# A change to a kernel

A Trainium2 kernel in raw Bass. Each change is traced through the code before it is run; then its result is given, and at the end why.

## The inputs

From the reference program:

~~~python
kernel_name = 'mk_recurrent_d2_jaxref_r8_4f5700'
~~~

The reference program's inputs, by name, type and shape:

~~~text
L0_attn_x: float32 [16, 256, 128]
L0_attn_Wq: float32 [128, 512]
L0_attn_Wk: float32 [128, 512]
L0_attn_Wv: float32 [128, 128]
L0_attn_Wg: float32 [128, 128]
L0_attn_Wgk1: float32 [128, 16]
L0_attn_Wgk2: float32 [16, 512]
L0_attn_bgk2: float32 [512]
L0_attn_Wo: float32 [128, 128]
L0_attn_gnw: float32 [32]
L0_ffn_Wg: float32 [8, 128]
L0_ffn_W1: float32 [8, 512, 128]
L0_ffn_b1: float32 [8, 512]
L0_ffn_Wo: float32 [128, 256]
L0_ffn_bo: float32 [128]
L1_attn_w_qkv: float32 [128, 384]
L1_attn_w_proj: float32 [128, 128]
L1_ffn_router_w: float32 [16, 128]
L1_ffn_router_bias: float32 [16]
L1_ffn_bank_mag: float32 [16, 128, 256]
L1_ffn_bank_freq: float32 [16, 128, 256]
L1_ffn_bank_phase: float32 [16, 256]
L1_ffn_bank_down: float32 [16, 256, 128]
L1_ffn_norm_w: float32 [128]
~~~

## The kernel

This version passes the check below. Parts that the changes do not touch are left out, as marked.

~~~python
import concourse.bass as bass
from concourse import mybir
from contextlib import ExitStack
F32 = mybir.dt.float32
BF16 = mybir.dt.bfloat16
I32 = mybir.dt.int32
ACT = mybir.ActivationFunctionType
ALU = mybir.AluOpType
AX = mybir.AxisListType.X
BLOCKED = "blocked"
NT = 32
NB = 16
NG = 8
E0, E1 = 8, 16
G0, G1 = 18, 20
TWO_PI = 6.2831845
INV2PI = 0.15915494309189535
MAGIC = 12582912.0
SETS = {"exp_and_others": (ACT.Exp, ACT.Tanh), "natural_log_exp_and_others": (ACT.Exp, ACT.Ln), "silu_and_others": (ACT.Tanh, ACT.Sin)}
TABLED = (ACT.Exp, ACT.Tanh, ACT.Ln, ACT.Sin)
class Tok:
    def __init__(self, sem=None, val=None, at=0.0):
        self.sem, self.val, self.at, self.used, self.queued = sem, val, at, False, False
class Op:
    def __init__(self, e, ws, f, tok, inc, us, more, func, stream, n):
        self.e, self.ws, self.f, self.tok, self.inc, self.us, self.more = e, ws, f, tok, inc, us, more
        self.func, self.stream, self.n, self.below = func, stream, n, 0.0
class Queues:
    ENG = ("pe", "act", "dve", "pool", "sp")
    def __init__(self, nc, ctx):
        self.sem = {e: ctx.enter_context(nc.semaphore(f"done_{e}")) for e in self.ENG}
        self.ops = []
        self.q = {e: [] for e in self.ENG}
        self.rings = {}
        self.clock = {e: 0.0 for e in self.ENG}
        self.latest, self.stream = 0.0, -1
        self.nc, self.ctx = nc, ctx
    def _flat(self, waits):
        ws = []
        for w in waits:
            ws += w if isinstance(w, (list, tuple)) else [w]
        return ws
    def _add(self, e, ws, f, tok, inc, us, more, func=None):
        begin = max([self.clock[e]] + [w.at + 0.15 for w in ws])
        self.clock[e] = begin + us
        tok.at = begin + us + more
        self.latest = max(self.latest, tok.at)
        self.ops.append(Op(e, ws, f, tok, inc, us, more, func, self.stream, len(self.ops)))
        return tok
    def op(self, e, f, *waits, us=0.2, func=None):
        return self._add(e, self._flat(waits), f, Tok(self.sem[e]), 1, us, 0.1 if e == "pe" else 0.0, func)
    def dma(self, e, f, ring, n, *waits, us=0.6, more=2.0):
        r = self.rings.setdefault(ring, [[], 0])
        if len(r[0]) < n:
            r[0].append([self.ctx.enter_context(self.nc.semaphore(f"dma_{ring}{len(r[0])}")), None])
        slot = r[0][r[1] % n]
        r[1] += 1
        ws = self._flat(([slot[1]] if slot[1] else [],) + waits)
        t = Tok(slot[0], (slot[1].val if slot[1] else 0) + 16)
        slot[1] = t
        return self._add(e, ws, f, t, 16, us, more)
    def order(self):
        of = {id(o.tok): o for o in self.ops}
        before, last = {}, {}
        for o in self.ops:
            before[o.n] = last.get((o.e, o.stream))
            last[o.e, o.stream] = o
        for o in reversed(self.ops):
            o.below += o.us + o.more
            for w in o.ws:
                p = of[id(w)]
                p.below = max(p.below, o.below + 0.15)
            p = before[o.n]
            if p:
                p.below = max(p.below, o.below - p.more)
        left = {e: [o for o in self.ops if o.e == e] for e in self.ENG}
        clock = {e: 0.0 for e in self.ENG}
        table = None
        best = {e: None for e in self.ENG}
        stale = set(self.ENG)
        waiting = {}
        for o in self.ops:
            for w in o.ws:
                waiting.setdefault(id(w), set()).add(o.e)
        look = 200
        slack = 0.3
        while True:
            for e in stale:
                seen, found = set(), None
                for i, o in enumerate(left[e][:look]):
                    if o.stream in seen:
                        continue
                    seen.add(o.stream)
                    if not all(w.queued for w in o.ws):
                        continue
                    at = max([clock[e]] + [w.at + 0.15 for w in o.ws])
                    load = 1.28 if o.func in TABLED and table not in SETS_OF[o.func] else 0.0
                    k = (max(at + load - clock[e] - slack, 0.0), -o.below)
                    if found is None or k < found[0]:
                        found = (k, i, o, at, load)
                best[e] = found
            c = [(f[3], e) for e, f in best.items() if f]
            if not c:
                break
            e = min(c)[1]
            _, i, o, at, load = best[e]
            del left[e][i]
            clock[e] = at + load + o.us
            if load:
                table = SETS_OF[o.func][0]
            o.tok.at = clock[e] + o.more
            o.tok.queued = True
            self.q[e].append(o)
            stale = {e} | waiting.get(id(o.tok), set())
        assert not any(left.values())
        self.end = max(clock.values())
        for e in ("act", "dve", "pool"):
            own = [o for o in self.q[e] if o.inc == 1]
            for a, b in zip(own, own[2:]):
                b.ws = b.ws + [a.tok]
        for o in self.ops:
            for w in o.ws:
                w.used = True
            if o.inc == 16:
                o.tok.used = True
    def count(self):
        for e in self.ENG:
            n = 0
            for o in self.q[e]:
                if o.inc == 1 and o.tok.used:
                    n += 1
                    o.tok.val = n
    def tables(self):
        funcs = [(i, o.func) for i, o in enumerate(self.q["act"]) if o.func in TABLED]
        loads, have = {}, None
        for k, (i, f) in enumerate(funcs):
            if have and f in SETS[have]:
                continue
            def serves(name):
                return next((m for m in range(k, len(funcs)) if funcs[m][1] not in SETS[name]), len(funcs))
            have = loads[i] = max(SETS_OF[f], key=serves)
        return loads
    def write(self, e, eng):
        seen = {}
        loads = self.tables() if e == "act" else {}
        for i, o in enumerate(self.q[e]):
# ... lines 147 to 157 left out
            if o.tok.used:
                ins.then_inc(o.tok.sem, o.inc)
SETS_OF = {f: [n for n, fs in SETS.items() if f in fs] for f in TABLED}
class Bank:
    def __init__(self, t):
        self.t, self.held, self._free = t, False, []
    @property
    def free(self):
        return self._free
    @free.setter
    def free(self, toks):
        self._free, self.held = toks, False
class Buf:
    def __init__(self, ap, free=()):
        self.ap, self.free = ap, list(free)
def build(nc, A, out):
    ctx = ExitStack()
    with ctx:
        Q = Queues(nc, ctx)
        op, dma = Q.op, Q.dma
        words = 53200
        arena = ctx.enter_context(nc.sbuf_tensor("arena", [128, words], F32))
        at = [0]
        def sb(n, dt=F32):
            w = n if dt in (F32, I32) else (n + 1) // 2
            o = at[0]
            at[0] += w
            assert at[0] <= words, at[0]
            v = arena[:, o:o + w]
            return v if dt == F32 else v.bitcast(dt)
        banks = [Bank(ctx.enter_context(nc.psum_tensor(f"bank{i}", [128, 512], F32))) for i in range(8)]
        def take(r=None):
            b = min((b for b in banks if not b.held), key=lambda b: max([w.at for w in b.free], default=0.0))
            b.held = True
            return b
        pe_rate = 1200
        def mm(o, l, r, *w, start=True, stop=True):
            us = max(64, r.free_size()) / pe_rate * (4 if r.dtype == F32 else 1)
            return op("pe", lambda e: e.matmul(o, l, r, start=start, stop=stop, skip_group_check=True), *w, us=us)
        def tr(o, i, ident, *w):
            return op("pe", lambda e: e.transpose(o, i, ident), *w, us=0.055)
        def act(o, i, f, *w, scale=1.0, bias=0.0):
            us = 0.08 + i.free_size() * 0.00083
            if not isinstance(bias, float):
                us += 0.09
            if f == ACT.Copy:
                return op("act", lambda e: e.activation(o, i, f, scale=scale), *w, us=us)
            return op("act", lambda e: e.activation(o, i, f, scale=scale, bias=bias), *w, us=us, func=f)
        def cost(eng, a):
            return 0.07 + a.free_size() * (0.00104 if eng == "dve" else 0.002)
        def tt(o, a, b, f, *w, eng="dve"):
            return op(eng, lambda e: e.tensor_tensor(o, a, b, f), *w, us=cost(eng, o))
        def ts(o, a, s1, s2, f1, f2, *w, eng="dve"):
            if s2 is None:
                return op(eng, lambda e: e.tensor_scalar(o, a, s1, None, f1), *w, us=cost(eng, o))
            return op(eng, lambda e: e.tensor_scalar(o, a, s1, s2, f1, f2), *w, us=cost(eng, o))
        def stt(o, a, s, b, f1, f2, *w):
            return op("dve", lambda e: e.scalar_tensor_tensor(o, a, s, b, f1, f2), *w, us=cost("dve", o))
        def cp(o, i, *w, eng="dve"):
            return op(eng, lambda e: e.tensor_copy(o, i), *w, us=cost(eng, o))
        def red(o, i, f, *w, negate=None):
            if negate:
                return op("dve", lambda e: e.tensor_reduce(o, i, AX, f, negate=True), *w, us=cost("dve", i))
            return op("dve", lambda e: e.tensor_reduce(o, i, AX, f), *w, us=cost("dve", i))
        def power(o, i, n, *w):
            return op("pool", lambda e: e.tensor_tensor(o, i, half[:, 0:n], ALU.pow), *w, t_half, us=0.3 + 0.17 * n)
        def recip(o, i, *w):
            return op("dve", lambda e: e.reciprocal(o, i), *w, us=0.1 + 0.007 * i.free_size())
        def fill(o, v, *w):
            return op("pool", lambda e: e.memset(o, v), *w, us=cost("pool", o))
        def bc(ap, axis, shape):
            return ap.unsqueeze(axis).to_broadcast(shape)
        def load(o, i, *w, us=0.6, more=2.5):
            return dma("sp", lambda e: e.dma_start(o, i), "ld", 24, *w, us=us, more=more)
        x = sb(4096).rearrange("p (t d) -> p t d", t=NT)
        xn = sb(4096).rearrange("p (t d) -> p t d", t=NT)
        xnT = sb(4096)
        s_all = sb(4096).rearrange("p (t d) -> p t d", t=NT)
        o_all = s_all
        cst = sb(128 * 6 + 24 + 64 + 80 + 1)
        ident, tri, ones = cst[:, 0:128], cst[:, 128:256], cst[:, 256:384]
# ... lines 239 to 284 left out
        oT = Buf(sb(512))
        gscr = Buf(sb(512))
        X1 = at[0]
        at[0] = X0
        MF = sb(16384, BF16).rearrange("p (z c) -> p z c", z=2)
        stage1 = [Buf(sb(1024)) for _ in range(2)]
        rsc1 = Buf(arena[:, at[0]:at[0] + 6144])
        DN = sb(4096)
# ... lines 293 to 299 left out
        at[0] = X1
# ... lines 301 to 309 left out
        at[0] = X1
        bufQs = Buf(sb(1024, BF16).rearrange("p (u c) -> p u c", u=2))
        bufKs = Buf(sb(1024, BF16).rearrange("p (u c) -> p u c", u=2))
# ... lines 313 to 315 left out
        PT = [Buf(sb(3072)) for _ in range(2)]
        ry = Buf(sb(32))
        yt = Buf(sb(256))
        yT = Buf(sb(256))
        at[0] = max(Y1, at[0])
        xTb = [Buf(sb(1024, BF16).rearrange("p (z c) -> p z c", z=2)) for _ in range(2)]
        xs = [nc.dram_tensor(f"xs{l}", (G * 512, 128), F32).ap() for l, G in enumerate((G0, G1))]
        ys = [nc.dram_tensor(f"ys{l}", (G * 512, 128), F32).ap() for l, G in enumerate((G0, G1))]
# ... lines 324 to 335 left out
        t_one = [fill(g1T[b].ap[0:32, :], 1.0) for b in range(2)]
# ... lines 337 to 342 left out
        t_ngTb = cp(negTb, negmT_c, t_cst)
        def split(dst, src, st, tok0, n=1024):
            done = []
            for c in range(src.shape[1] // n):
# ... lines 347 to 357 left out
        def weights0():
            tw1.extend((yield from split(W1, A["W1"], stage0, [], 512)))
        zt = [[], []]
        def zeros():
            while len(tw1) < 8:
                yield BLOCKED
            for l, G in enumerate((G0, G1)):
                v = xs[l].rearrange("(p r) d -> p (r d)", p=128)
                n = G * 512
                for o in range(0, n, 1024):
                    m = min(1024, n - o)
                    zt[l].append(dma("sp", lambda e, v=v, o=o, m=m: e.dma_start(v[:, o:o + m], zero[:, 0:m]), "zf", 20, t_zero))
                    yield
# ... lines 371 to 374 left out
        def norm(l, g, ready, free):
# ... lines 376 to 388 left out
            t = power(rs, va, 4, t)
            t = tt(xo, xo, bc(rs, 2, [128, 4, 128]), ALU.mult, t)
            t_n[l][g] = t
            yield
            b = take("B2")
            for k in range(4):
                t2 = tr(b.t[:, 128 * k:128 * k + 128], xn[:, 4 * g + k, :], ident, t, t_cst, b.free)
            t2 = act(xnT[:, 512 * g:512 * g + 512], b.t[:, :], ACT.Copy, t2, free)
            b.free = [t2]
            t_xT[l][g] = t2
            yield
        res, scat, ydone, tab = {}, {}, {}, {}
        def route(l, E, rs_):
            R = rs_.ap
            free = rs_.free
            o = [0]
            def s(n, dt=F32):
                w = n if dt == F32 else (n + 1) // 2
                v = R[:, o[0]:o[0] + w]
                o[0] += w
                return v if dt == F32 else v.bitcast(dt)
            n = NT * E
            L3 = s(n).rearrange("p (t e) -> p t e", e=E)
# ... lines 412 to 425 left out
            O = s(2 * n, BF16)
            Oem = O.rearrange("p (e k t) -> p e k t", e=E, k=2)
            tO = []
            for k in range(2):
# ... lines 430 to 432 left out
                t = red(ix, cand, ALU.max, t)
                t = tt(cand, bc(rev[E], 1, sh), bc(ix, 2, sh), ALU.is_equal, t)
                t2 = cp(Oem[:, :, k, :].rearrange("p e t -> p t e"), cand, t)
                tO.append(t2)
                yield
                if k == 0:
                    if l == 0:
                        cexp = s(n).rearrange("p (t e) -> p t e", e=E)
                        td = tt(cexp, L3, bc(m[0], 2, sh), ALU.subtract, t2)
                        t_e = act(cexp, cexp, ACT.Exp, td)
                    t = stt(L3, cand, -1e30, L3, ALU.mult, ALU.add, t2)
            N = 64 * E
            nh = N // 2
            cu, to, inc = s(N), s(N), s(N)
            for lhs, tl, dst in ((trib, t_trib, cu), (onesb, t_onb, to)):
                for i in range(2):
                    c = take("B2")
                    t = mm(c.t[:, 0:nh], lhs, O[:, nh * i:nh * i + nh], tO, tl, c.free)
                    t = act(dst[:, nh * i:nh * i + nh], c.t[:, 0:nh], ACT.Copy, t)
                    c.free = [t]
            t_to = t
            onesc = s(N)
            t = fill(onesc, 1.0, free)
            yield
            t = op("dve", lambda e: e.tensor_tensor_scan(inc, onesc, to, 0.0, ALU.mult, ALU.add), t, t_to, us=2.2)
            t_ex = tt(inc, inc, to, ALU.subtract, t)
            to3 = to.rearrange("p (e b) -> p e b", e=E)
            ne, nt_, en = s(E), s(E), s(E)
            t = red(ne, to3, ALU.add, t_ex)
            sh2 = [128, E, 64]
            t = tt(to3, bc(ne, 2, sh2), bc(thr, 1, sh2), ALU.is_gt, t)
            t = red(nt_, to3, ALU.add, t)
            t = op("dve", lambda e: e.tensor_tensor_scan(en, onesc[:, 0:E], nt_, 0.0, ALU.mult, ALU.add), t)
            t_en = t
            t = tt(nt_, en, nt_, ALU.subtract, t)
# ... lines 468 to 523 left out
        def scatter(l):
            while len(zt[l]) < (G0, G1)[l] // 2:
                yield BLOCKED
            toks = []
            for t_ in range(NT):
                for k in range(2):
                    toks.append(dma("pool", lambda e, t_=t_, k=k: e.indirect_dma_start(
                        xs[l][:, :], bass.IndirectOffsetOnAxis(ap=slot_i[l][:, 32 * k + t_:32 * k + t_ + 1], axis=0),
                        xn[:, t_, :], None), "sc", 16, res[l], t_n[l][t_ // 4], zt[l], us=1.05, more=2.5))
                if t_ % 4 == 3:
                    yield
            scat[l] = toks
        s_tok = [[None] * NG, [None] * NG]
        n1, n2 = [0], [0]
        part_of = {}
        def gla1():
            for b in range(NB):
                i2 = b % 2
                while t_xT[0][b // 2] is None or n2[0] < b - 1:
                    yield BLOCKED
                cols = slice(256 * b, 256 * b + 256)
                tx = t_xT[0][b // 2]
                k = take("A1")
                t = mm(k.t[0:16, 0:256], Wgk1, xnT[:, cols], tx, t_gk1, k.free)
                G = g1T[i2]
                t_g1 = act(G.ap[0:16, :], k.t[0:16, 0:256], ACT.Copy, t, t_one, G.free)
                k.free = [t_g1]
                yield
                e, r = bufE, bufR
                for hp in range(2):
                    k = take("A1")
                    for h in range(2):
                        hh = 2 * hp + h
                        t = mm(k.t[:, 256 * h:256 * h + 256], Wgk2[0:17, 128 * hh:128 * hh + 128], G.ap[0:17, :], t_g1, t_gk2, k.free)
                    hs = slice(512 * hp, 512 * hp + 512)
                    t_a = act(e.ap[:, hs], k.t[:, :], ACT.Abs, t, e.free)
# ... lines 560 to 569 left out
                P, N = bufP[i2], bufN
# ... lines 571 to 584 left out
                for hp in range(2):
                    hs = slice(512 * hp, 512 * hp + 512)
                    k = take("A1")
                    for h in range(2):
                        hh = 2 * hp + h
                        t = mm(k.t[:, 256 * h:256 * h + 256], Wk[:, 128 * hh:128 * hh + 128], xnT[:, cols], t_wk, k.free)
                    t_k = tt(ki.ap[:, hs], k.t[:, :], N.ap[:, hs], ALU.mult, t, t_N, ki.free)
                    k.free = [t_k]
                    yield t
                N.free = [t_k]
                v = bufV[i2]
                k = take("A1")
                for u in range(2):
                    t = mm(k.t[:, 256 * u:256 * u + 256], xnT[:, 256 * b + 128 * u:256 * b + 128 * u + 128], Wvg, t_wvg, k.free)
                kv = k.t[:, :].rearrange("p (u z c) -> p u z c", u=2, z=2)
                v3 = v.ap.rearrange("p (u c) -> p u c", u=2)
                t_v = act(v3, kv[:, :, 0, :], ACT.Copy, t, v.free)
                gr = gring[b // 2 % 2]
                gv = gr.ap.rearrange("p (w u c) -> p w u c", w=2, u=2)[:, b % 2]
                t_g = act(gv, kv[:, :, 1, :], ACT.Copy, t, gr.free if b % 2 == 0 else [])
                k.free = [t_g]
                part_of[b] = (t_q, t_k, t_v, t_g)
                n1[0] = b + 1
                yield t
        def gla2():
            for b in range(NB):
                while n1[0] <= b or len(zt[1]) < G1 // 2:
                    yield BLOCKED
                i2 = b % 2
                t_q, t_k, t_v, t_g = part_of[b]
                P, qg, ki, v, AT, kT = bufP[i2], bufQ[i2], bufK[i2], bufV[i2], bufAT, bufKT
                q4 = qg.ap.rearrange("p (h c) -> p h c", h=4)
                k4 = ki.ap.rearrange("p (h c) -> p h c", h=4)
                for u in range(2):
                    us = slice(128 * u, 128 * u + 128)
                    k = take("A2")
                    for h in range(4):
                        t_tr = tr(k.t[:, 128 * h:128 * h + 128], k4[:, h, us], ident, t_k, t_cst, k.free)
                    t_kT = act(kT.ap[:, 512 * u:512 * u + 512], k.t[:, :], ACT.Copy, t_tr, kT.free)
                    k.free = [t_kT]
                    yield t_tr
                for u in range(2):
                    us = slice(128 * u, 128 * u + 128)
                    k = take("A2")
                    for h in range(4):
                        t = mm(k.t[:, 128 * h:128 * h + 128], k4[:, h, us], q4[:, h, us], t_q, t_k, k.free)
                    t_A = tt(AT.ap[:, 512 * u:512 * u + 512].rearrange("p (h c) -> p h c", h=4),
                             k.t[:, :].rearrange("p (h c) -> p h c", h=4), bc(maskA, 1, [128, 4, 128]), ALU.mult, t, AT.free, t_cst)
                    k.free = [t_A]
                    yield t
# ... lines 635 to 643 left out
                S = bufS
# ... lines 645 to 662 left out
                for u in range(2):
                    for h in range(4):
                        oc = slice(128 * u + 32 * h, 128 * u + 32 * h + 32)
                        t = mm(k.t[:, oc], AT.ap[:, 512 * u + 128 * h:512 * u + 128 * h + 128], v.ap[:, 128 * u + 32 * h:128 * u + 32 * h + 32],
                               t_A, t_v, k.free, stop=False)
                        for c in range(2):
                            n = 2 * u + c
                            if n:
                                t = mm(k.t[64 * c:64 * c + 64, oc], q4[:, h, 64 * n:64 * n + 64], S.ap[:, 128 * (n - 1) + 32 * h:128 * (n - 1) + 32 * h + 32],
                                       t_S[n - 1], start=False, stop=True)
                AT.free, v.free, S.free, qg.free = [t], [t], [t], [t]
                t_o = act(o_all[:, 2 * b:2 * b + 2, :], k.t[:, 0:256].rearrange("p (u c) -> p u c", u=2), ACT.Copy, t, *zt)
                k.free = [t_o]
                n2[0] = b + 1
                yield
                if b % 2 == 0:
                    continue
                g = b // 2
                of = o_all[:, 4 * g:4 * g + 4, :].rearrange("p t d -> p (t d)")
                o8 = of.rearrange("p (a c) -> p a c", c=32)
                gr = gring[g % 2]
                s3 = gscr.ap
                ms = ostats[:, 16 * g:16 * g + 16]
                t = act(s3, of, ACT.Square, t_o, gscr.free)
                t = red(ms, s3.rearrange("p (a c) -> p a c", c=32), ALU.add, t)
                t = ts(ms, ms, 1.0 / 32, 1e-5, ALU.mult, ALU.add, t)
                t = power(ms, ms, 16, t)
                te = act(s3, gr.ap, ACT.Tanh, t, t_g, scale=0.5)
                yield
                t = tt(o8, o8, bc(ms, 2, [128, 16, 32]), ALU.mult, t)
                te = stt(s3, s3, 1.0, gr.ap, ALU.add, ALU.mult, te)
                t = tt(of, of, s3, ALU.mult, te, t)
                gscr.free = [t]
                gr.free = [te]
                yield
                k = take("A2")
                for c in range(4):
                    t2 = tr(k.t[:, 128 * c:128 * c + 128], o_all[:, 4 * g + c, :], ident, t, k.free)
                t3 = act(oT.ap, k.t[:, :], ACT.Copy, t2, oT.free)
                k.free = [t3]
                yield
                k = take("A2")
                for c in range(4):
                    t2 = mm(k.t[:, 128 * c:128 * c + 128], oT.ap[:, 128 * c:128 * c + 128], Wo, t3, t_wos, k.free)
                oT.free = [t2]
                t4 = act(of, k.t[:, :], ACT.Copy, t2)
                k.free = [t4]
                s_tok[0][g] = t4
                yield
        up_done = [0, 0]
        h_tok = {}
        def rows(l, g, xsb):
            b = xsb[g % 2]
            src = xs[l][512 * g:512 * g + 512, :].rearrange("(j p) d -> p j d", p=128)
            return dma("sp", lambda e: e.dma_start(b.ap.rearrange("p (j d) -> p j d", j=4), src), "xs", 2, scat[l], b.free)
        def turn(l, g, xsb, ld):
            k = take("B2")
            for j in range(4):
                t = tr(k.t[:, 128 * j:128 * j + 128], xsb[g % 2].ap[:, 128 * j:128 * j + 128], ident, ld, k.free)
            xsb[g % 2].free = [t]
            b = xTb[g % 2]
            t = act(b.ap[:, 0, :], k.t[:, :], ACT.Copy, t, b.free)
            t = tt(b.ap[:, 1, :], k.t[:, :], b.ap[:, 0, :], ALU.subtract, t)
            k.free = [t]
            return t
        def up(l, E, W, g, j, k, *w):
            b = xTb[g % 2]
            c4 = slice(128 * j, 128 * j + 128)
            def f(e):
                v = e.value_load(ei[l][0:1, 4 * g + j:4 * g + j + 1], min_val=0, max_val=E - 1)
                for c in range(4):
                    hi = W[:, 0, bass.DynSlice(v * 512 + 128 * c, 128)]
                    lo = W[:, 1, bass.DynSlice(v * 512 + 128 * c, 128)]
                    o = k.t[:, 128 * c:128 * c + 128]
                    e.matmul(o, hi, b.ap[:, 0, c4], start=True, stop=False, skip_group_check=True)
                    e.matmul(o, hi, b.ap[:, 1, c4], start=False, stop=False, skip_group_check=True)
                    r = e.matmul(o, lo, b.ap[:, 0, c4], start=False, stop=True, skip_group_check=True)
                return r
            return op("pe", f, *w, us=0.9)
        def store(l, g, k, yb, t):
            y = yb[g % 2]
            t = cp(y.ap, k.t[:, :], t, y.free)
            k.free = [t]
            dst = ys[l][512 * g:512 * g + 512, :].rearrange("(j p) d -> p j d", p=128)
            t = dma("sp", lambda e: e.dma_start(dst, y.ap.rearrange("p (j d) -> p j d", j=4)), "ys", 8, t)
            y.free = [t]
            return t
        def ffn0_up():
            while 0 not in scat:
                yield BLOCKED
            while len(tw1) < 8:
# ... lines 754 to 807 left out
        x_tok = [[None] * NG, [None] * NG]
        got_of = {}
        def fetch(l, g):
            sc = cbuf[g % 2]
            Y = sc.ap.rearrange("p (k t d) -> p k t d", k=2, t=4)
            got = []
            for t_ in range(4 * g, 4 * g + 4):
                for k in range(2):
                    got.append(dma("pool", lambda e, t_=t_, k=k: e.indirect_dma_start(
                        Y[:, k, t_ % 4, :], None, ys[l][:, :],
                        bass.IndirectOffsetOnAxis(ap=slot_i[l][:, 32 * k + t_:32 * k + t_ + 1], axis=0)),
                        "ga", 16, ydone[l], sc.free, us=1.05, more=2.5))
            got_of[l, g] = got
        def fetches(l):
            while l not in ydone:
                yield BLOCKED
            if l == 0:
                cbuf[0].free = tab[0]
            for g in range(NG):
                while g >= 2 and x_tok[l][g - 2] is None:
                    yield BLOCKED
                fetch(l, g)
                yield
        def comb(l, g):
# ... lines 832 to 834 left out
            Y = sc.ap.rearrange("p (k t d) -> p k t d", k=2, t=4)
# ... lines 836 to 869 left out
        def mha_init():
            l0y = ydone[0]
            for b in (bufQs, bufKs, *bufQK, *bufQ2, *bufVe, *PT, ry, yt, yT):
                b.free = list(l0y)
            t1 = fill(bufQs.ap, 0.0, l0y)
            t2 = fill(bufKs.ap, 1.0, l0y)
            t3 = [fill(b.ap, 1.0, l0y) for b in bufVe]
            return t1, t2, t3
        def mha1():
            while 0 not in ydone:
                yield BLOCKED
            t_qs0, t_ks0, t_ve = mha_init()
            for b in range(NB):
                while t_xT[1][b // 2] is None or m2[0] < b - 1:
                    yield BLOCKED
                QK = bufQK[b % 2]
                V = bufVe[b % 2]
                for u in range(2):
                    tl = 2 * b + u
                    k = take("A1")
                    t = mm(k.t[:, 0:384], xnT[:, 128 * tl:128 * tl + 128], Wqkv, t_xT[1][b // 2], t_qkv, k.free)
                    pq = k.t[:, 0:128].rearrange("p (h c) -> p h c", h=16)
                    pk = k.t[:, 128:256].rearrange("p (h c) -> p h c", h=16)
                    q = bufQs.ap[:, u, :].rearrange("p (h z c) -> p h z c", h=16, z=4)
                    kk = bufKs.ap[:, u, :].rearrange("p (h y z c) -> p h y z c", h=16, y=2, z=2)
                    sh = [128, 16, 2, 8]
                    t1 = act(q[:, :, 0:2, :], bc(pq, 2, sh), ACT.Copy, t, bufQs.free, t_qs0)
                    t2 = act(kk[:, :, :, 0, :], bc(pk, 2, sh), ACT.Copy, t, bufKs.free, t_ks0)
                    t3 = act(V.ap[:, u, :, 0:8], k.t[:, 256:384].rearrange("p (h c) -> p h c", h=16), ACT.Copy, t, V.free, t_ve)
                    t4 = tt(q[:, :, 2, :], pq, q[:, :, 0, :], ALU.subtract, t1, t3)
                    t5 = tt(kk[:, :, 0, 1, :], pk, kk[:, :, 0, 0, :], ALU.subtract, t2, t3)
                    pv = k.t[:, 256:384].rearrange("p (h c) -> p h c", h=16)
                    t3 = tt(V.ap[:, u, :, 8:16], pv, V.ap[:, u, :, 0:8], ALU.subtract, t3)
                    k.free = [t3]
                    yield
                    k = take("A1")
                    kb = k.t[:, :].bitcast(BF16)
                    for z, src in ((0, bufQs), (1, bufKs)):
                        for g in range(4):
                            t = tr(kb[:, 512 * z + 128 * g:512 * z + 128 * g + 128], src.ap[:, u, 128 * g:128 * g + 128], identb, t4, t5, t_idb, k.free)
                    t6 = cp(QK.ap[:, :, :, 128 * u:128 * u + 128], kb.rearrange("p (z g q) -> p z g q", z=2, g=4), t, QK.free)
                    k.free = [t6]
                    yield
                bufKs.free = [t]
                tm = []
                for u, rnd in ((0, 0), (1, 0), (1, 1)):
                    gs = range(4) if u == 0 else range(2 * rnd, 2 * rnd + 2)
                    w = 128 * (u + 1)
                    for i0 in (0, 2):
                        two = [(i, take("A1")) for i in (i0, i0 + 1)]
                        for n, g in enumerate(gs):
                            for i, k in two:
                                p = slice(32 * i, 32 * i + 24)
                                mm(k.t[:, w * n:w * n + w], QK.ap[p, 0, g, 128 * u:128 * u + 128], QK.ap[p, 1, g, 0:w], t6, k.free,
                                   start=(n == 0), stop=False)
                        for i, k in two:
                            kv = k.t[:, :].rearrange("p (n c) -> p n c", c=w)
                            tp = t = mm(kv[:, :, w - 128:w], identb, bc(negb, 1, [128, len(gs), 128]), t_ngb, start=False)
                            mo = bufQs.ap[:, u, :].rearrange("p (g i c) -> p g i c", g=4, i=4)[:, gs[0]:gs[0] + len(gs), i, 24]
                            t = red(mo, kv, ALU.max, t, negate=True)
                            k.free = [t]
                            tm.append(t)
                        yield tp
                Q2 = bufQ2[b % 2]
                k = take("A1")
                kb = k.t[:, :].bitcast(BF16)
                for u in range(2):
                    for g in range(4):
                        t = tr(kb[:, 256 * g + 128 * u:256 * g + 128 * u + 128], bufQs.ap[:, u, 128 * g:128 * g + 128], identb, tm, k.free)
                t7 = act(Q2.ap, kb.rearrange("p (g q) -> p g q", g=4), ACT.Copy, t, Q2.free)
                k.free = [t7]
                bufQs.free = [t]
                m_of[b] = (t6, t7, t3)
                m1[0] = b + 1
                yield
        pt_of, pv = {}, [0]
        def mha2():
            sc = 8 ** -0.5
            for b in range(NB):
                while m1[0] <= b:
                    yield BLOCKED
                t6, t7, t_v = m_of[b]
                KT, Q2 = bufQK[b % 2].ap[:, 1], bufQ2[b % 2].ap
                for r in range(2):
                    while pv[0] < 2 * b + r - 1:
                        yield BLOCKED
                    B = PT[r]
                    P = (B.ap[:, 0:2048].rearrange("p (i g q) -> p i g q", g=2, i=4),
                         B.ap[:, 2048:3072].rearrange("p (i g q) -> p i g q", g=2, i=4))
                    te = []
                    for kt in range(2):
                        w = 256 - 128 * kt
                        for i0 in (0, 2):
# ... lines 963 to 968 left out
                            for i, k in two:
                                kv = k.t[:, 0:2 * w].rearrange("p (n c) -> p n c", c=w)
                                t = mm(kv[:, :, 0:128], identb, bc(negTb, 1, [128, 2, 128]), t_ngTb, start=False)
                                t2 = act(P[kt][:, i], kv, ACT.Exp, t, B.free, scale=sc)
                                k.free = [t2]
                                te.append(t2)
                            yield t
                    if r == 1:
                        bufQK[b % 2].free = [t]
                        bufQ2[b % 2].free = [t]
                    pt_of[b, r] = te
        def mha3():
            while len(tmf) < 8 or t_xT[1][NG - 1] is None:
                yield BLOCKED
            for z in stage1:
                z.free = z.free + tmf
            for b in range(NB):
                V = bufVe[b % 2]
                for r in range(2):
                    while (b, r) not in pt_of:
                        yield BLOCKED
                    t_v = m_of[b][2]
                    te = pt_of[b, r]
                    B = PT[r]
                    P = (B.ap[:, 0:2048], B.ap[:, 2048:3072])
                    lows = (stage1[r], nscr)
                    L = (stage1[r].ap.bitcast(BF16), nscr.ap.bitcast(BF16))
# ... lines 996 to 1023 left out
                    y4 = yt.ap.rearrange("p (u h c) -> p u h c", u=2, h=16)[:, :, 8 * r:8 * r + 8, :]
                    t1 = recip(r3, ov[:, :, :, 16:17].rearrange("p u h o -> p u (h o)"), t, ry.free if r == 0 else [])
                    t2 = cp(y4, ov[:, :, :, 8:16], t, yt.free if r == 0 else [])
                    t2 = tt(y4, y4, ov[:, :, :, 0:8], ALU.add, t2)
                    ko.free = [t2]
                    t2 = tt(y4, y4, bc(r3, 3, [128, 2, 8, 8]), ALU.mult, t1, t2)
                    yield
                ry.free = [t2]
                m2[0] = b + 1
                k = take("A3")
                for u in range(2):
                    t = tr(k.t[:, 128 * u:128 * u + 128], yt.ap[:, 128 * u:128 * u + 128], ident, t2, k.free)
                yt.free = [t]
                t3 = act(yT.ap, k.t[:, 0:256], ACT.Copy, t, yT.free)
                k.free = [t3]
                yield
                k = take("A3")
                for u in range(2):
                    t = mm(k.t[:, 128 * u:128 * u + 128], yT.ap[:, 128 * u:128 * u + 128], Wproj, t3, t_proj, k.free)
                yT.free = [t]
                t4 = act(s_all[:, 2 * b:2 * b + 2, :].rearrange("p t d -> p (t d)"), k.t[:, 0:256], ACT.Copy, t, x_tok[0][b // 2])
                k.free = [t4]
                if b % 2:
                    s_tok[1][b // 2] = t4
                yield
        tmf, t_dn = [], []
        def weights1():
            while s_tok[0][NG - 1] is None:
                yield BLOCKED
            for b in stage1:
                b.free = [s_tok[0][NG - 1]]
            tmf.extend((yield from split(MF, A["MF"], stage1, [s_tok[0][NG - 1]])))
            while 1 not in tab or t_w[1] is None:
                yield BLOCKED
            t_dn.append(load(DN, A["DN"], rsc1.free))
        up1 = [0, 0]
        def ffn1_up():
# ... lines 1061 to 1072 left out
            for g in range(G1):
                while up1[1] < g - 1:
                    yield BLOCKED
                T, U, R = tb[g % 2], ub[g % 2], rbuf[g % 2]
# ... lines 1077 to 1094 left out
        def ffn1_mid():
            for g in range(G1):
                while up1[0] <= g:
                    yield BLOCKED
                T, U, R = tb[g % 2].ap, ub[g % 2].ap, rbuf[g % 2].ap
# ... lines 1100 to 1124 left out
                    def down(e, k=k, j=j, g=g):
                        v = e.value_load(ei[1][0:1, 4 * g + j:4 * g + j + 1], min_val=0, max_val=E1 - 1)
                        for c in range(2):
                            h0 = 256 * j + 128 * c
                            m = e.matmul(k.t[:, 128 * j:128 * j + 128], tb[g % 2].ap[:, h0:h0 + 128],
                                         DN[:, bass.DynSlice(v * 256 + 128 * c, 128)], start=(c == 0), stop=(c == 1), skip_group_check=True)
                        return m
# ... lines 1132 to 1138 left out
        def first():
            for g in range(NG):
                yield from norm(0, g, [t_x[g]], [])
            yield from route(0, E0, rsc0)
            yield from scatter(0)
        def mid():
            for g in range(NG):
                while x_tok[0][g] is None:
                    yield BLOCKED
                yield from norm(1, g, [x_tok[0][g]], scat[0] + [s_tok[0][g]])
            rsc1.free = [s_tok[0][NG - 1]]
            late["ph"] = load(phe[0:16, :], A["phase"], cbuf[1].free)
            yield from route(1, E1, rsc1)
            cbuf[1].free = tab[1]
            yield from scatter(1)
        def combs(l, odd):
            for g in range(odd, NG, 2):
                yield from comb(l, g)
        def last():
            od = out.rearrange("(t p) d -> p t d", p=128)
            for g in range(NG):
                while x_tok[1][g] is None:
                    yield BLOCKED
                dma("sp", lambda e, g=g: e.dma_start(od[:, 4 * g:4 * g + 4, :], x[:, 4 * g:4 * g + 4, :]), "out", 8, x_tok[1][g])
# ... lines 1163 to 1184 left out
        def prelude():
            yield
            late["wo0"] = load(Wo0, A["Wo0"])
            late["bo"] = load(bo_b, A["bo"])
            late["qkv"] = load(Wqkv, A["Wqkv"])
            late["proj"] = load(Wproj, A["Wproj"])
            late["rb"] = load(rb, A["rb"])
            late["nw"] = load(nw, A["nw"])
# ... lines 1193 to 1196 left out
        rsc0.free = []
# ... lines 1198 to 1203 left out
        def _(eng):
            Q.write("pe", eng)
        @block.scalar
        def _(eng):
            Q.write("act", eng)
        @block.vector
        def _(eng):
            Q.write("dve", eng)
        @block.gpsimd
        def _(eng):
            Q.write("pool", eng)
        @block.sync
        def _(eng):
            Q.write("sp", eng)
            for t in ends:
                eng.wait_ge(t.sem, t.val)
def _layout(v):
    import numpy as np
# ... lines 1222 to 1229 left out
    a["gnw"] = c(np.tile(v["L0_attn_gnw"], 4)[:, None])
# ... lines 1231 to 1252 left out
def kernel(**inputs):
# ... lines 1254 to 1259 left out
    for name, a in _layout({k: np.asarray(z) for k, z in inputs.items()}).items():
        arrays[f"in_{name}"] = a
        aps[name] = nc.dram_tensor(f"in_{name}", a.shape, mb.dt.from_np(a.dtype), kind="ExternalInput").ap()
    out = nc.dram_tensor("out_x", (4096, 128), mb.dt.float32, kind="ExternalOutput").ap()
# ... lines 1264 to 1267 left out
~~~

## The check

Each version is built for the chip and then run in the instruction-level simulator with its race detector on. The run must end, and the outputs must be finite and agree with the reference within bounds. A version can fail by a data race, a semaphore race, a deadlock, NaN or inf, wrong values, a read of memory that it has not written, or a refusal by the build. The simulator fills memory that was never written with NaN and refuses most reads of bytes that still belong to an earlier tile.

## Change 1, to the kernel above

~~~diff
--- before.py
+++ after.py
@@ -25,6 +25,7 @@
     def __init__(self, e, ws, f, tok, inc, us, more, func, stream, n):
         self.e, self.ws, self.f, self.tok, self.inc, self.us, self.more = e, ws, f, tok, inc, us, more
         self.func, self.stream, self.n, self.below = func, stream, n, 0.0
+        self.other = None
 class Queues:
     ENG = ("pe", "act", "dve", "pool", "sp")
     def __init__(self, nc, ctx):
@@ -49,6 +50,10 @@
         return tok
     def op(self, e, f, *waits, us=0.2, func=None):
         return self._add(e, self._flat(waits), f, Tok(self.sem[e]), 1, us, 0.1 if e == "pe" else 0.0, func)
+    def either(self, e, f, us, e2, f2, us2, *waits):
+        t = self.op(e, f, *waits, us=us)
+        self.ops[-1].other = (e2, f2, us2)
+        return t
     def dma(self, e, f, ring, n, *waits, us=0.6, more=2.0):
         r = self.rings.setdefault(ring, [[], 0])
         if len(r[0]) < n:
@@ -73,7 +78,7 @@
             p = before[o.n]
             if p:
                 p.below = max(p.below, o.below - p.more)
-        left = {e: [o for o in self.ops if o.e == e] for e in self.ENG}
+        left = {e: [o for o in self.ops if o.e == e or o.other and o.other[0] == e] for e in self.ENG}
         clock = {e: 0.0 for e in self.ENG}
         table = None
         best = {e: None for e in self.ENG}
@@ -81,7 +86,7 @@
         waiting = {}
         for o in self.ops:
             for w in o.ws:
-                waiting.setdefault(id(w), set()).add(o.e)
+                waiting.setdefault(id(w), set()).update((o.e, o.other[0]) if o.other else (o.e,))
         look = 200
         slack = 0.3
         while True:
@@ -90,7 +95,8 @@
                 for i, o in enumerate(left[e][:look]):
                     if o.stream in seen:
                         continue
-                    seen.add(o.stream)
+                    if not o.other:
+                        seen.add(o.stream)
                     if not all(w.queued for w in o.ws):
                         continue
                     at = max([clock[e]] + [w.at + 0.15 for w in o.ws])
@@ -104,14 +110,29 @@
                 break
             e = min(c)[1]
             _, i, o, at, load = best[e]
-            del left[e][i]
+            stale = {e}
+            if o.other:
+                e2, f2, us2 = o.other
+                here, there = (e, o.e) if e == e2 else (e, e2)
+                us = {o.e: o.us, e2: us2}
+                if max(clock[there], at) + us[there] < at + us[here] - 0.05:
+                    e = there
+                    at = max(clock[there], at)
+                if e == e2:
+                    o.e, o.f, o.us, o.tok.sem = e2, f2, us2, self.sem[e2]
+                for z in (here, there):
+                    left[z].remove(o)
+                    stale.add(z)
+                load = 0.0
+            else:
+                left[e].remove(o)
             clock[e] = at + load + o.us
             if load:
                 table = SETS_OF[o.func][0]
             o.tok.at = clock[e] + o.more
             o.tok.queued = True
             self.q[e].append(o)
-            stale = {e} | waiting.get(id(o.tok), set())
+            stale |= waiting.get(id(o.tok), set())
         assert not any(left.values())
         self.end = max(clock.values())
         for e in ("act", "dve", "pool"):
@@ -225,6 +246,9 @@
             return op("dve", lambda e: e.reciprocal(o, i), *w, us=0.1 + 0.007 * i.free_size())
         def fill(o, v, *w):
             return op("pool", lambda e: e.memset(o, v), *w, us=cost("pool", o))
+        def move(o, i, *w):
+            return Q.either("act", lambda e: e.activation(o, i, ACT.Copy), 0.08 + i.free_size() * 0.00083,
+                            "dve", lambda e: e.tensor_copy(o, i), cost("dve", o), *w)
         def bc(ap, axis, shape):
             return ap.unsqueeze(axis).to_broadcast(shape)
         def load(o, i, *w, us=0.6, more=2.5):
@@ -393,7 +417,7 @@
             b = take("B2")
             for k in range(4):
                 t2 = tr(b.t[:, 128 * k:128 * k + 128], xn[:, 4 * g + k, :], ident, t, t_cst, b.free)
-            t2 = act(xnT[:, 512 * g:512 * g + 512], b.t[:, :], ACT.Copy, t2, free)
+            t2 = move(xnT[:, 512 * g:512 * g + 512], b.t[:, :], t2, free)
             b.free = [t2]
             t_xT[l][g] = t2
             yield
@@ -448,7 +472,7 @@
                 for i in range(2):
                     c = take("B2")
                     t = mm(c.t[:, 0:nh], lhs, O[:, nh * i:nh * i + nh], tO, tl, c.free)
-                    t = act(dst[:, nh * i:nh * i + nh], c.t[:, 0:nh], ACT.Copy, t)
+                    t = move(dst[:, nh * i:nh * i + nh], c.t[:, 0:nh], t)
                     c.free = [t]
             t_to = t
             onesc = s(N)
@@ -546,7 +570,7 @@
                 k = take("A1")
                 t = mm(k.t[0:16, 0:256], Wgk1, xnT[:, cols], tx, t_gk1, k.free)
                 G = g1T[i2]
-                t_g1 = act(G.ap[0:16, :], k.t[0:16, 0:256], ACT.Copy, t, t_one, G.free)
+                t_g1 = move(G.ap[0:16, :], k.t[0:16, 0:256], t, t_one, G.free)
                 k.free = [t_g1]
                 yield
                 e, r = bufE, bufR
@@ -598,10 +622,10 @@
                     t = mm(k.t[:, 256 * u:256 * u + 256], xnT[:, 256 * b + 128 * u:256 * b + 128 * u + 128], Wvg, t_wvg, k.free)
                 kv = k.t[:, :].rearrange("p (u z c) -> p u z c", u=2, z=2)
                 v3 = v.ap.rearrange("p (u c) -> p u c", u=2)
-                t_v = act(v3, kv[:, :, 0, :], ACT.Copy, t, v.free)
+                t_v = move(v3, kv[:, :, 0, :], t, v.free)
                 gr = gring[b // 2 % 2]
                 gv = gr.ap.rearrange("p (w u c) -> p w u c", w=2, u=2)[:, b % 2]
-                t_g = act(gv, kv[:, :, 1, :], ACT.Copy, t, gr.free if b % 2 == 0 else [])
+                t_g = move(gv, kv[:, :, 1, :], t, gr.free if b % 2 == 0 else [])
                 k.free = [t_g]
                 part_of[b] = (t_q, t_k, t_v, t_g)
                 n1[0] = b + 1
@@ -620,7 +644,7 @@
                     k = take("A2")
                     for h in range(4):
                         t_tr = tr(k.t[:, 128 * h:128 * h + 128], k4[:, h, us], ident, t_k, t_cst, k.free)
-                    t_kT = act(kT.ap[:, 512 * u:512 * u + 512], k.t[:, :], ACT.Copy, t_tr, kT.free)
+                    t_kT = move(kT.ap[:, 512 * u:512 * u + 512], k.t[:, :], t_tr, kT.free)
                     k.free = [t_kT]
                     yield t_tr
                 for u in range(2):
@@ -671,7 +695,7 @@
                                 t = mm(k.t[64 * c:64 * c + 64, oc], q4[:, h, 64 * n:64 * n + 64], S.ap[:, 128 * (n - 1) + 32 * h:128 * (n - 1) + 32 * h + 32],
                                        t_S[n - 1], start=False, stop=True)
                 AT.free, v.free, S.free, qg.free = [t], [t], [t], [t]
-                t_o = act(o_all[:, 2 * b:2 * b + 2, :], k.t[:, 0:256].rearrange("p (u c) -> p u c", u=2), ACT.Copy, t, *zt)
+                t_o = move(o_all[:, 2 * b:2 * b + 2, :], k.t[:, 0:256].rearrange("p (u c) -> p u c", u=2), t, *zt)
                 k.free = [t_o]
                 n2[0] = b + 1
                 yield
@@ -698,14 +722,14 @@
                 k = take("A2")
                 for c in range(4):
                     t2 = tr(k.t[:, 128 * c:128 * c + 128], o_all[:, 4 * g + c, :], ident, t, k.free)
-                t3 = act(oT.ap, k.t[:, :], ACT.Copy, t2, oT.free)
+                t3 = move(oT.ap, k.t[:, :], t2, oT.free)
                 k.free = [t3]
                 yield
                 k = take("A2")
                 for c in range(4):
                     t2 = mm(k.t[:, 128 * c:128 * c + 128], oT.ap[:, 128 * c:128 * c + 128], Wo, t3, t_wos, k.free)
                 oT.free = [t2]
-                t4 = act(of, k.t[:, :], ACT.Copy, t2)
+                t4 = move(of, k.t[:, :], t2)
                 k.free = [t4]
                 s_tok[0][g] = t4
                 yield
@@ -721,7 +745,7 @@
                 t = tr(k.t[:, 128 * j:128 * j + 128], xsb[g % 2].ap[:, 128 * j:128 * j + 128], ident, ld, k.free)
             xsb[g % 2].free = [t]
             b = xTb[g % 2]
-            t = act(b.ap[:, 0, :], k.t[:, :], ACT.Copy, t, b.free)
+            t = move(b.ap[:, 0, :], k.t[:, :], t, b.free)
             t = tt(b.ap[:, 1, :], k.t[:, :], b.ap[:, 0, :], ALU.subtract, t)
             k.free = [t]
             return t
@@ -741,7 +765,7 @@
             return op("pe", f, *w, us=0.9)
         def store(l, g, k, yb, t):
             y = yb[g % 2]
-            t = cp(y.ap, k.t[:, :], t, y.free)
+            t = move(y.ap, k.t[:, :], t, y.free)
             k.free = [t]
             dst = ys[l][512 * g:512 * g + 512, :].rearrange("(j p) d -> p j d", p=128)
             t = dma("sp", lambda e: e.dma_start(dst, y.ap.rearrange("p (j d) -> p j d", j=4)), "ys", 8, t)
@@ -893,9 +917,9 @@
                     q = bufQs.ap[:, u, :].rearrange("p (h z c) -> p h z c", h=16, z=4)
                     kk = bufKs.ap[:, u, :].rearrange("p (h y z c) -> p h y z c", h=16, y=2, z=2)
                     sh = [128, 16, 2, 8]
-                    t1 = act(q[:, :, 0:2, :], bc(pq, 2, sh), ACT.Copy, t, bufQs.free, t_qs0)
-                    t2 = act(kk[:, :, :, 0, :], bc(pk, 2, sh), ACT.Copy, t, bufKs.free, t_ks0)
-                    t3 = act(V.ap[:, u, :, 0:8], k.t[:, 256:384].rearrange("p (h c) -> p h c", h=16), ACT.Copy, t, V.free, t_ve)
+                    t1 = move(q[:, :, 0:2, :], bc(pq, 2, sh), t, bufQs.free, t_qs0)
+                    t2 = move(kk[:, :, :, 0, :], bc(pk, 2, sh), t, bufKs.free, t_ks0)
+                    t3 = move(V.ap[:, u, :, 0:8], k.t[:, 256:384].rearrange("p (h c) -> p h c", h=16), t, V.free, t_ve)
                     t4 = tt(q[:, :, 2, :], pq, q[:, :, 0, :], ALU.subtract, t1, t3)
                     t5 = tt(kk[:, :, 0, 1, :], pk, kk[:, :, 0, 0, :], ALU.subtract, t2, t3)
                     pv = k.t[:, 256:384].rearrange("p (h c) -> p h c", h=16)
@@ -907,7 +931,7 @@
                     for z, src in ((0, bufQs), (1, bufKs)):
                         for g in range(4):
                             t = tr(kb[:, 512 * z + 128 * g:512 * z + 128 * g + 128], src.ap[:, u, 128 * g:128 * g + 128], identb, t4, t5, t_idb, k.free)
-                    t6 = cp(QK.ap[:, :, :, 128 * u:128 * u + 128], kb.rearrange("p (z g q) -> p z g q", z=2, g=4), t, QK.free)
+                    t6 = move(QK.ap[:, :, :, 128 * u:128 * u + 128], kb.rearrange("p (z g q) -> p z g q", z=2, g=4), t, QK.free)
                     k.free = [t6]
                     yield
                 bufKs.free = [t]
@@ -936,7 +960,7 @@
                 for u in range(2):
                     for g in range(4):
                         t = tr(kb[:, 256 * g + 128 * u:256 * g + 128 * u + 128], bufQs.ap[:, u, 128 * g:128 * g + 128], identb, tm, k.free)
-                t7 = act(Q2.ap, kb.rearrange("p (g q) -> p g q", g=4), ACT.Copy, t, Q2.free)
+                t7 = move(Q2.ap, kb.rearrange("p (g q) -> p g q", g=4), t, Q2.free)
                 k.free = [t7]
                 bufQs.free = [t]
                 m_of[b] = (t6, t7, t3)
@@ -1034,14 +1058,14 @@
                 for u in range(2):
                     t = tr(k.t[:, 128 * u:128 * u + 128], yt.ap[:, 128 * u:128 * u + 128], ident, t2, k.free)
                 yt.free = [t]
-                t3 = act(yT.ap, k.t[:, 0:256], ACT.Copy, t, yT.free)
+                t3 = move(yT.ap, k.t[:, 0:256], t, yT.free)
                 k.free = [t3]
                 yield
                 k = take("A3")
                 for u in range(2):
                     t = mm(k.t[:, 128 * u:128 * u + 128], yT.ap[:, 128 * u:128 * u + 128], Wproj, t3, t_proj, k.free)
                 yT.free = [t]
-                t4 = act(s_all[:, 2 * b:2 * b + 2, :].rearrange("p t d -> p (t d)"), k.t[:, 0:256], ACT.Copy, t, x_tok[0][b // 2])
+                t4 = move(s_all[:, 2 * b:2 * b + 2, :].rearrange("p t d -> p (t d)"), k.t[:, 0:256], t, x_tok[0][b // 2])
                 k.free = [t4]
                 if b % 2:
                     s_tok[1][b // 2] = t4
~~~

### Trace

1. Hunks in order.
 - `Op.__init__`: adds `self.other = None`.
 - `Queues.either`: makes an op on `e` and records a second engine, closure and cost.
 - `order`, `left` and `waiting`: an op with `other` sits in two candidate lists, and both engines are refreshed when its inputs get queued.
 - `order`, `seen`: an op with `other` no longer closes its stream to later ops.
 - `order`, commit: picks an engine, may rewrite `o.e, o.f, o.us, o.tok.sem`, and removes the op from both lists.
 - `move`: ACT Copy or DVE `tensor_copy`.
 - `norm`: xnT copy. `route`: four copies into `cu` and `to`.
 - `gla1`: g1T rows, v, gring. `gla2`: kT, `o_all`, oT, `of`.
 - `turn`: bf16 high part. `store`: y.
 - `mha1`: q, kk, V, QK, Q2. `mha3`: yT, `s_all`.

2. Commit arithmetic. With `e == e2`, `here, there = (e, o.e)`; otherwise `(e, e2)`. The switch to `there` needs a finish more than 0.05 us earlier. `if e == e2` rewrites the op after the final choice. Both lists lose it through `left[z].remove(o)`. Does any op go out twice, or stay behind? `assert not any(left.values())` and the two removals close that.

3. Semaphores. Does a consumer wait on the old engine's semaphore? Waits hold the `Tok` object, and `o.tok.sem` is changed on that same object. `count` runs over `self.q[e]` and numbers each used op in its final queue. Each engine semaphore is incremented only by its own engine, by `ins.then_inc(o.tok.sem, o.inc)`. The counts stay monotone per engine, so no mismatched increment appears. Part of `write` is left out (lines 147 to 157), and nothing is assumed of it beyond emitting the waits in `o.ws`.

4. Deadlock. An op is queued only when `all(w.queued for w in o.ws)`. The queues are therefore one topological order. The waits added by `zip(own, own[2:])` point backward in the same queue. No cycle can form.

5. Legality. ACT and DVE both read PSUM and write SBUF by the Trainium skill's PSUM page. The destinations in `move` are all SBUF: xnT, `dst`, G, v3, gv, kT, o_all, oT, of, xTb, y, q, kk, V, QK, Q2, yT, s_all. `tensor_copy(o, i)` and `activation(o, i, ACT.Copy)` are forms the kernel already uses. POOL is never an alternative. The build has no visible cause to refuse.

6. Lost program order. Formerly successive Copy ops of one stream were all on ACT, a strict FIFO, with the distance-2 completion waits added. A token of the last one stood for the earlier ones. Now two successive moves can go to different queues, and a later one can overtake an earlier one whose inputs are late. Every place that keeps only the last token needs testing.

7. `route`, l = 0, E = 8: N = 512, nh = 256. The loop is
 `t = mm(c.t[:, 0:nh], lhs, O[...], tO, tl, c.free)`
 `t = move(dst[:, nh * i:nh * i + nh], c.t[:, 0:nh], t)`
 `c.free = [t]`.
 Four trips: cu first half, cu second half, to first half, to second half. Then `t_to = t`, the fourth token only. No list is kept.

8. Engines by the cost model, with both idle. The bf16 mm costs 256/1200 = 0.213 us. The ACT move costs 0.08 + 256 × 0.00083 = 0.292; the DVE move costs 0.07 + 256 × 0.00104 = 0.336. Count time from the first move being ready.
 - Move 0 at 0: the tie goes to "act", ending at 0.29.
 - Move 1 at 0.21: DVE is free at 0.21 and ACT at 0.29. DVE starts first. The switch test is 0.29 + 0.29 < 0.21 + 0.34 − 0.05, which is false, so DVE, ending at 0.55.
 - Move 2 (to, first half) at 0.43: ACT is free, DVE is not, so ACT, ending at 0.72.
 - Move 3 (to, second half) at 0.64: DVE is free at 0.55 and ACT at 0.72, so DVE. The test 0.72 + 0.29 < 0.64 + 0.34 − 0.05 is false.
 The two halves of `to` land on different engines. Other load changes the exact pattern, but nothing ties the halves to one engine.

9. The reader is `t = op("dve", lambda e: e.tensor_tensor_scan(inc, onesc, to, 0.0, ...), t, t_to, us=2.2)`, where `t` is the pool fill. It reads all of `to`, 512 columns. Its waits are the pool token and `t_to`, now a DVE token in step 8. Does anything carry ACT's completion of move 2 to DVE? Move 3 waits only on its PE matmul. That matmul waits on `tO`, `tl` and `c.free`. The bank `c` comes from `take`, the bank whose last release is earliest among those not held, so it is not forced to be move 2's bank. The distance-2 waits stay inside one queue. The read of to[:, 0:256] is then unordered with ACT's write. If move 3 falls on ACT and move 2 on DVE, with the scan directly behind move 2 in DVE's queue, ACT's token likewise leaves DVE's write covered only by queue order, and the Trainium skill says that the DVE drain does not make same-engine read-after-write safe. The suspicion stands.

10. `gla1`: `t_v = move(v3, kv[:, :, 0, :], t, v.free)`, then `t_g = move(gv, kv[:, :, 1, :], t, ...)`, then `k.free = [t_g]`. Both read one bank and become ready on the same matmul token. With both engines idle, t_v goes to ACT and t_g to DVE at the same start. The bank's next matmul waits on t_g alone, so t_v's read can be unordered with that write. The two reads also meet in one bank on all quadrants, which the Trainium skill's PSUM page names as a collision, reads against reads included. Later PE waits on ACT may cover the first hazard for some trips; none is required by the printed lines.

11. `gla2`: `t_o` of even b is not stored. For b = 1, `act(s3, of, ACT.Square, t_o, gscr.free)` reads tiles 0 to 3 of o_all, with t_o of b = 1 only. The b = 0 write on DVE with the b = 1 write on ACT gives another unordered pair, unless a wait in between happens to cover it. The kT pair keeps only the last `t_kT`; its readers are left out.

12. `mha1`: t6 for u = 0 is overwritten by t6 for u = 1. The score matmuls read `QK.ap[p, 1, g, 0:w]` with w = 256 under the last t6 only, the same pattern. By contrast q/kk close: t4 waits on t1 and t3, t5 on t2 and t3, and the release is a later DVE op.

13. Single-token sites. `norm`: one move, one bank, `b.free = [t2]`; closed. `turn`: the subtract waits on the move and then releases the bank; closed. `store`: the DMA waits on the move; closed. yT and oT: one move each, with their tokens passed to the matmul; closed.

14. Weighing. The scheduler itself neither deadlocks nor mixes semaphores. The loss is in tokens that relied on one engine's FIFO. `route` for layer 0 is met early, and its split between ACT and DVE follows from the cost model; the bank release in `gla1` and o_all come next. A race detector should report unordered access before wrong values are compared. The forecast is a data race.

Verdict before the run: it fails with a data race (chance of passing: 4 in 100).

### Result

The version failed with a data race.

~~~text
PsumBankConflict: PSUM bank conflict (core 0): DVE READ(bank3) and the earlier Activation READ(bank3) both use PSUM bank 3, partitions 0-31, and nothing orders them: the earlier instruction is Activation instruction #43 and engine DVE is only synchronized with Activation instructions through #41.
Prior Instruction I-18811 : ACT Activation wait:S[done_act]>=41 out=[dt.float32@arena_set+37810:[[53200, 128], [1, 256]]] in=[dt.float32@bank3_set:[[512, 128], [256, 2], [1, 128]], 0, 1, 0] func=ActivationFunctionType.Copy  update:S[done_act]++1
Current Instruction I-22131 : DVE TensorCopy wait:S[done_dve]>=78 out=[dt.float32@arena_set+25010:[[53200, 128], [1, 256]]] in=[dt.float32@bank3_set+128:[[512, 128], [256, 2], [1, 128]]]  update:S[done_dve]++1
~~~

## Trying a fix

Step 10 found this. Activation #43, out arena+37810, is `t_v`; the DVE TensorCopy, out arena+25010 from bank3+128, is `t_g`. Both read bank 3, partitions 0-31, and DVE knows Activation only through #41. Chaining the moves supplies the order; steps 9, 11, 12 and the even `t_g` likewise.

~~~diff
--- before.py
+++ after.py
@@ -469,9 +469,10 @@
             nh = N // 2
             cu, to, inc = s(N), s(N), s(N)
+            t_to = []
             for lhs, tl, dst in ((trib, t_trib, cu), (onesb, t_onb, to)):
                 for i in range(2):
                     c = take("B2")
                     t = mm(c.t[:, 0:nh], lhs, O[:, nh * i:nh * i + nh], tO, tl, c.free)
-                    t = move(dst[:, nh * i:nh * i + nh], c.t[:, 0:nh], t)
+                    t = t_to = move(dst[:, nh * i:nh * i + nh], c.t[:, 0:nh], t, t_to)
                     c.free = [t]
             t_to = t
@@ -562,4 +563,5 @@
         part_of = {}
         def gla1():
+            g_tok = []
             for b in range(NB):
                 i2 = b % 2
@@ -626,5 +628,5 @@
                 gr = gring[b // 2 % 2]
                 gv = gr.ap.rearrange("p (w u c) -> p w u c", w=2, u=2)[:, b % 2]
-                t_g = move(gv, kv[:, :, 1, :], t, gr.free if b % 2 == 0 else [])
+                g_tok = t_g = move(gv, kv[:, :, 1, :], t, t_v, g_tok, gr.free if b % 2 == 0 else [])
                 k.free = [t_g]
                 part_of[b] = (t_q, t_k, t_v, t_g)
@@ -632,4 +634,5 @@
                 yield t
         def gla2():
+            o_tok, t_kT = [], []
             for b in range(NB):
                 while n1[0] <= b or len(zt[1]) < G1 // 2:
@@ -645,5 +648,5 @@
                     for h in range(4):
                         t_tr = tr(k.t[:, 128 * h:128 * h + 128], k4[:, h, us], ident, t_k, t_cst, k.free)
-                    t_kT = move(kT.ap[:, 512 * u:512 * u + 512], k.t[:, :], t_tr, kT.free)
+                    t_kT = move(kT.ap[:, 512 * u:512 * u + 512], k.t[:, :], t_tr, t_kT, kT.free)
                     k.free = [t_kT]
                     yield t_tr
@@ -696,5 +699,5 @@
                                        t_S[n - 1], start=False, stop=True)
                 AT.free, v.free, S.free, qg.free = [t], [t], [t], [t]
-                t_o = move(o_all[:, 2 * b:2 * b + 2, :], k.t[:, 0:256].rearrange("p (u c) -> p u c", u=2), t, *zt)
+                o_tok = t_o = move(o_all[:, 2 * b:2 * b + 2, :], k.t[:, 0:256].rearrange("p (u c) -> p u c", u=2), t, o_tok, *zt)
                 k.free = [t_o]
                 n2[0] = b + 1
@@ -901,4 +904,5 @@
             return t1, t2, t3
         def mha1():
+            t6 = []
             while 0 not in ydone:
                 yield BLOCKED
@@ -919,6 +923,6 @@
                     sh = [128, 16, 2, 8]
                     t1 = move(q[:, :, 0:2, :], bc(pq, 2, sh), t, bufQs.free, t_qs0)
-                    t2 = move(kk[:, :, :, 0, :], bc(pk, 2, sh), t, bufKs.free, t_ks0)
-                    t3 = move(V.ap[:, u, :, 0:8], k.t[:, 256:384].rearrange("p (h c) -> p h c", h=16), t, V.free, t_ve)
+                    t2 = move(kk[:, :, :, 0, :], bc(pk, 2, sh), t, t1, bufKs.free, t_ks0)
+                    t3 = move(V.ap[:, u, :, 0:8], k.t[:, 256:384].rearrange("p (h c) -> p h c", h=16), t, t2, V.free, t_ve)
                     t4 = tt(q[:, :, 2, :], pq, q[:, :, 0, :], ALU.subtract, t1, t3)
                     t5 = tt(kk[:, :, 0, 1, :], pk, kk[:, :, 0, 0, :], ALU.subtract, t2, t3)
@@ -932,5 +936,5 @@
                         for g in range(4):
                             t = tr(kb[:, 512 * z + 128 * g:512 * z + 128 * g + 128], src.ap[:, u, 128 * g:128 * g + 128], identb, t4, t5, t_idb, k.free)
-                    t6 = move(QK.ap[:, :, :, 128 * u:128 * u + 128], kb.rearrange("p (z g q) -> p z g q", z=2, g=4), t, QK.free)
+                    t6 = move(QK.ap[:, :, :, 128 * u:128 * u + 128], kb.rearrange("p (z g q) -> p z g q", z=2, g=4), t, t6, QK.free)
                     k.free = [t6]
                     yield
@@ -1003,4 +1007,5 @@
                     pt_of[b, r] = te
         def mha3():
+            y_tok = []
             while len(tmf) < 8 or t_xT[1][NG - 1] is None:
                 yield BLOCKED
@@ -1066,5 +1071,5 @@
                     t = mm(k.t[:, 128 * u:128 * u + 128], yT.ap[:, 128 * u:128 * u + 128], Wproj, t3, t_proj, k.free)
                 yT.free = [t]
-                t4 = move(s_all[:, 2 * b:2 * b + 2, :].rearrange("p t d -> p (t d)"), k.t[:, 0:256], t, x_tok[0][b // 2])
+                y_tok = t4 = move(s_all[:, 2 * b:2 * b + 2, :].rearrange("p t d -> p (t d)"), k.t[:, 0:256], t, y_tok, x_tok[0][b // 2])
                 k.free = [t4]
                 if b % 2:
~~~

Each move that shares a bank or stands for an earlier move now waits for that move, on whichever engine it runs, so the last token again covers the set. Every added wait points to an op made earlier, so no cycle forms, and no memory is added. The risk lies in left-out lines: a reader there may still rely on the former Activation queue order, and this first conflict could have hidden it. Passing is likelier than not. Chance of passing: 72 in 100.

The patched version passed the check.

The run confirms that the version with the chained moves passes the check; it was not run on a chip. The waits of `t_g` on `t_v`, and of `t2` on `t1` and `t3` on `t2`, cure the shared-bank reads. The chains in `cu` and `to`, `gring` (`g_tok`), kT, o_all, QK and `s_all` order more than needed: readers that wait for the tokens of all the copies they read would do, and copies in different banks need no order between them. No hunk was tested alone.

## Why change 1 failed

The deciding rule is on the Trainium skill's PSUM page: two engines may not use one bank and quadrant at the same time, reads included. Before the change both copies were `act(...)` on the strict ACT FIFO, so no two engines met there and the later token could stand for both.

A chip could return wrong data: the page measured ScalarE-read against VectorE-read overlap as `PSUM_COLLISION`, status 1004. This kernel on a chip: not run.

The trace in hindsight. The forecast was right, and step 10 decided it.
- Step 14, "`route` for layer 0 is met early ... the bank release in `gla1` and o_all come next": wrong as an order of failures. The first report was the `gla1` read pair, neither `route` nor the bank release; `first` runs eight `norm`s before `route`.
- Step 12, "q/kk close": false. The moves `t1`, `t2`, `t3` read one bank with no mutual wait; the patched version chains them.
- Step 6, "Copy ops of one stream were all on ACT": false for `t6` and for `store`, which were `cp` on DVE.

Step 13 skipped the `s_all` pair, which the patched version chains through `y_tok`. Step 10 passed over the even `t_g`: `te` reads both halves of `gr.ap` but waits on the odd one's token; `g_tok` covers it.

Step 8's numbers recount. The faults that steps 9, 11 and 12 suspect (`to`, o_all, kT, QK) are closed in the patched version; the message neither confirms nor refutes them. Step 3 leaned on part of `write`, left out.

To carry over. When a change lets the scheduler choose between ACT and DVE for a copy, find every pair of accesses to one PSUM bank and quadrant that can now fall on two engines, reads included, and require an order between them, by a direct wait or through other waits; where one token stands for two copies, require both tokens or such an order.
